# A change to a kernel

A Trainium2 kernel in raw Bass. Each change is traced through the code before it is run; then its result is given, and at the end why.

## The inputs

From the reference program:

~~~python
kernel_name = 'mk_vit_tower_d1_tok_img1024_r4_b172aa'
~~~

The reference program's inputs, by name, type and shape:

~~~text
x: float32 [8, 256, 256, 1]
L0_tok_Wa: float32 [1024, 1]
L0_tok_ba: float32 [1]
L0_tok_Wd1: float32 [3072, 3]
L0_tok_bd1: float32 [3]
L0_tok_Wd2: float32 [12288, 3]
L0_tok_bd2: float32 [3]
L0_tok_Wd3: float32 [49152, 3]
L0_tok_bd3: float32 [3]
L0_attn_A: float32 [64]
L0_attn_Wb: float32 [256, 64]
L0_attn_bb: float32 [64]
L0_attn_Wc: float32 [64, 256]
L0_attn_bc: float32 [256]
L0_attn_Wd: float32 [256, 256]
L0_attn_bd: float32 [256]
L0_attn_Wdelta: float32 [256, 64]
L0_attn_bdelta: float32 [64]
L0_ffn_clip_x: float32 [1]
L0_ffn_clip_down: float32 [1]
L0_ffn_w_gate: float32 [704, 256]
L0_ffn_w_up: float32 [704, 256]
L0_ffn_w_down: float32 [256, 704]
~~~

## The kernel

This version passes the check below. Parts that the changes do not touch are left out, as marked.

~~~python
from contextlib import ExitStack
import concourse.bass as bass
from concourse import mybir
def build_tower(nc, x, dot_weights, mixer_weights, channel_params, row_params, gate_rows, up_rows, down_rows, out):
    fp32, bf16, i16 = mybir.dt.float32, mybir.dt.bfloat16, mybir.dt.int16
    ALU, ACT, AX = mybir.AluOpType, mybir.ActivationFunctionType, mybir.AxisListType
    ABSMAX = bass.bass_isa.ReduceOp.absmax
    P = 128
    IMAGES, T, C, _ = x.shape
    HALVES = 2
    B = IMAGES // HALVES
    S = P // B
    R = T // S
    CH = C // P
    HID = P // 2
    INTER = down_rows.shape[2] - HID
    NT = INTER // P
    REST = INTER - NT * P
    TILES = NT + 1
    BLK = 512
    NBLK = HALVES * P * R // BLK
    TPB = BLK // P
    PAIR = B // 2 * T
    QMAX = 127.0
    EPS = 1e-5
    NW = 10
    A_, V_, H_, D_ = range(4)
    REF_ORDER = (H_, V_, D_)
    with ExitStack() as ctx:
        def sb(name, shape, dt=fp32):
            return ctx.enter_context(nc.sbuf_tensor(name, shape, dt))
        def sem(name):
            return ctx.enter_context(nc.semaphore(name))
        class Arena:
            def __init__(self, name, floats):
                self.tensor, self.floats, self.at = sb(name, [P, floats]), floats, 0
            def take(self, shape, dt=fp32, size=4):
# ... lines 38 to 47 left out
                sizes = dict(zip(names, shape[1:]))
                return v.rearrange(f"p ({' '.join(names)}) -> p {' '.join(names)}", **sizes) if len(names) > 1 else v
            def clear(self):
                self.at = 0
# ... lines 52 to 54 left out
        state_mem = Arena("state_mem", (7 * HALVES + 4 + 2 * HALVES) * PAIR)
# ... lines 56 to 136 left out
        diag = sb("diag", [P, CH, P])
        dn_row = sb("dn_row", [P, C])
        out_row = sb("out_row", [P, C])
        sig = sb("sig", [P, 3, 2])
        xmax = sb("xmax", [P, 3])
# ... lines 142 to 148 left out
        xq = state_mem.take([P, HALVES, R, C], bf16, 2)
        xqT = state_mem.take([P, NBLK, CH, BLK], bf16, 2)
        NU = NBLK * NT + NBLK // 2
        SIL, UPS = 5, 2
        silu = state_mem.take([P, SIL, BLK])
        early.clear()
        act = early.take([P, NU, BLK])
        amax = sb("amax", [P, NU // 2])
        amaxg = sb("amaxg", [P, NU // 2])
        amax1 = sb("amax1", [P, 1])
        ascale = sb("ascale", [P, 1])
        ainv = sb("ainv", [P, 1])
        raw.clear()
        act_i = raw.take([P, NU, BLK], i16, 2)
        up_s = raw.take([P, UPS, BLK])
        middle.clear()
        act_q = middle.take([P, NU, BLK], bf16, 2)
        WARM = (14, 20, 31, 6)
        NPAIR = HALVES * R // 2
        state_mem.clear()
        scaled = state_mem.take([P, 4, 2 * C])
        early.clear()
        res = early.take([P, NPAIR, 2 * C])
        bank = [ctx.enter_context(nc.psum_tensor(f"bank{n}", [P, 512], fp32)) for n in range(8)]
        OWN = [4, 0]
        def own(half, k):
            return bank[OWN[half] + k]
        def xq_bank(k, c):
            n = 6 + c if k == 0 else 6 + (k + 1) % 2
            at = 0 if k == 0 else c * BLK
            return bank[n][:, :].bitcast(bf16)[:, at:at + BLK]
        def down_bank(n, i):
            return bank[0 if (n, i) == (NPAIR - 1, 1) else n]
        x_in = [sem(f"x_in{n}") for n in range(3)]
        wT_in = sem("wT_in")
# ... lines 184 to 187 left out
        dve_seq, act_seq = sem("dve_seq"), sem("act_seq")
# ... lines 189 to 191 left out
        dots_done, part_ready, logits_done = sem("dots_done"), sem("part_ready"), sem("logits_done")
        z_ready, ez_ready, wts_ready, v_ready = sem("z_ready"), sem("ez_ready"), sem("wts_ready"), sem("v_ready")
        var_ready, rstd_ready, nmr_ready = sem("var_ready"), sem("rstd_ready"), sem("nmr_ready")
        xn_ready, xn_late_ready, xnT_psum, xnT_ready = sem("xn_ready"), sem("xn_late_ready"), sem("xnT_psum"), sem("xnT_ready")
        proj_done, relu_ready, sp_ready = sem("proj_done"), sem("relu_ready"), sem("sp_ready")
        delta_ready, rate_ready, bbar_ready = sem("delta_ready"), sem("rate_ready"), sem("bbar_ready")
        alog_ready, edn_ready, eup_ready, hT_ready = sem("alog_ready"), sem("edn_ready"), sem("eup_ready"), sem("hT_ready")
        mix_done, mix_added, bias3_ready = sem("mix_done"), sem("mix_added"), sem("bias3_ready")
        acol_a, acol_b, acol_ready = sem("acol_a"), sem("acol_b"), sem("acol_ready")
        winv_ready, wi_ready, wq_ready = sem("winv_ready"), sem("wi_ready"), sem("wq_ready")
        wqT_psum, wqT_ready = sem("wqT_psum"), sem("wqT_ready")
        diag_ready, dn_psum = sem("diag_ready"), sem("dn_psum")
        clip_e = sem("clip_e")
        xmax_ready, gmax_ready, xinv_ready = sem("xmax_ready"), sem("gmax_ready"), sem("xinv_ready")
        xqi_ready, gscale_ready = sem("xqi_ready"), sem("gscale_ready")
        xq_ready, xqT_psum, xqT_ready = sem("xq_ready"), sem("xqT_psum"), sem("xqT_ready")
        gate_done, up_done, silu_ready, act_ready = sem("gate_done"), sem("up_done"), sem("silu_ready"), sem("act_ready")
        amax_ready, amaxg_ready, ainv_ready = sem("amax_ready"), sem("amaxg_ready"), sem("ainv_ready")
        xqT_dve_ready, up_out, pool_act_ready = sem("xqT_dve_ready"), sem("up_out"), sem("pool_act_ready")
        acti_ready, actq_ready = sem("acti_ready"), sem("actq_ready")
        down_done, scaled_ready, res_ready = sem("down_done"), sem("scaled_ready"), sem("res_ready")
        dve_res_ready, stored = sem("dve_res_ready"), sem("stored")
        class Steps:
            def __init__(self, engine, semaphore):
                self.engine, self.semaphore, self.n = engine, semaphore, 0
            def mark(self, instruction):
                self.n += 1
                instruction.then_inc(self.semaphore, 1)
                return self.n
            def wait(self, n):
                self.engine.wait_ge(self.semaphore, n)
            def link(self, instruction):
                self.wait(self.mark(instruction))
        units = []
        for k in range(NBLK):
            units += [(t, k, None) for t in range(NT)]
            if k % 2:
                units.append((NT, k - 1, k))
        unit_of = {}
        for u, (t, k0, k1) in enumerate(units):
            unit_of[t, k0] = u
            if k1 is not None:
                unit_of[t, k1] = u
        UNITS_BY_BLOCK = [sum(1 for _, k0, k1 in units if max(k0, k1 or 0) <= k) for k in range(NBLK)]
        QUANT_ORDER, BLOCK_DONE = [], {}
        for k in range(NBLK):
            if k % 2 == 0:
                QUANT_ORDER.append(unit_of[NT, k])
            QUANT_ORDER += [unit_of[t, k] for t in range(NT)]
            BLOCK_DONE[k] = len(QUANT_ORDER)
        ROUND_ON_DVE = QUANT_ORDER[0:6:2] + QUANT_ORDER[6::3]
        POOL_PAIRS = (0, 1, 2, 3, 4)
        POOL_UNITS = (1, 3, 5, 7, 9, 11, 13, 15, 17, 19)
        def pool_units(n):
            return sum(1 for u in range(n) if u in POOL_UNITS)
        def dve_units(n):
            return n - pool_units(n)
        block = ctx.enter_context(nc.Block())
        @block.sync
        def _(sp_eng):
            xv = x.rearrange("(h b) (s r) c o -> h (b s) r (c o)", h=HALVES, s=S)
            sp_eng.dma_start(xt[:, 0, 0:R // 2, :], xv[0][:, 0:R // 2, :]).then_inc(x_in[0], 16)
            sp_eng.dma_start(xt[:, 0, R // 2:R, :], xv[0][:, R // 2:R, :]).then_inc(x_in[1], 16)
            sp_eng.dma_start(wT[:, :], dot_weights).then_inc(wT_in, 16)
            sp_eng.dma_start(xt[:, 1, :, :], xv[1]).then_inc(x_in[2], 16)
            sp_eng.dma_start(rows_in[:, :], row_params).then_inc(rows_sem, 16)
            sp_eng.dma_start(cols[:, :], channel_params).then_inc(col_in, 16)
            sp_eng.dma_start(wg_f[:, :, :], gate_rows).then_inc(gate_in, 16)
            sp_eng.dma_start(wu_f[:, :, :], up_rows).then_inc(up_in, 16)
            sp_eng.dma_start(wdn_f[:, :, :], down_rows).then_inc(down_in, 16)
            sp_eng.dma_start(mixer_w[:, :], mixer_weights).then_inc(mixer_in, 16)
            ov = out.rearrange("(h b) (s q r) c -> h q (b s) (r c)", h=HALVES, s=S, r=2)
            on_dve = 0
            for n in range(NPAIR):
                for cut in ((slice(0, 2 * C),) if n < NPAIR - 1 else (slice(0, C), slice(C, 2 * C))):
                    if n in POOL_PAIRS:
                        sp_eng.wait_ge(res_ready, POOL_PAIRS.index(n) + 1)
                    else:
                        on_dve += 1
                        sp_eng.wait_ge(dve_res_ready, on_dve)
                    sp_eng.dma_start(ov[n // (R // 2)][n % (R // 2)][:, cut], res[:, n, cut]).then_inc(stored, 16)
            sp_eng.wait_ge(stored, 16 * (NPAIR + 1))
        @block.gpsimd
        def _(pool):
            seq = Steps(pool, pool_seq)
            seq.mark(nc.gpsimd.memset(ident[:, :], 0.0))
            seq.link(nc.gpsimd.memset(ones[:, :], 1.0))
            nc.gpsimd.affine_select(out=ident[:, :], in_=ident[:, :], compare_op=ALU.not_equal, fill=1.0, base=0,
                                    pattern=[[-1, P]], channel_multiplier=1).then_inc(ident_ready, 1)
            seq.link(nc.gpsimd.affine_select(out=same_image[:, :], in_=ones[:, :], compare_op=ALU.is_ge, fill=0.0,
                                             base=0, pattern=[[-S, B], [0, S]], channel_multiplier=1))
            nc.gpsimd.affine_select(out=same_image[:, :], in_=same_image[:, :], compare_op=ALU.is_ge, fill=0.0,
                                    base=S - 1, pattern=[[S, B], [0, S]], channel_multiplier=-1).then_inc(pool_seq, 1)
            seq.n += 1
            seq.link(nc.gpsimd.memset(strip_mask[:, :, :], 0.0))
            for level, (lo, hi) in enumerate(((0, 3), (3, 6), (6, NW))):
                for b in range(B):
                    step = seq.mark(nc.gpsimd.affine_select(
                        out=strip_mask[:, lo:hi, :], in_=strip_mask[:, lo:hi, :], compare_op=ALU.not_equal,
                        fill=0.5 ** (level + 1), base=-S * b, pattern=[[0, hi - lo], [-1, S]], channel_multiplier=1))
                    seq.wait(step)
            seq.mark(nc.gpsimd.memset(minus_half[:, :], -0.5))
            for k, scale in enumerate((0.25, 0.0625, 0.015625, 0.015625)):
                seq.mark(nc.gpsimd.memset(level_scale[:, k:k + 1], scale))
            seq.mark(nc.gpsimd.memset(ones3[:, :], 1.0))
            seq.link(nc.gpsimd.memset(restart[:, :], 1.0))
            seq.link(nc.gpsimd.memset(restart[:, 0:PAIR:T], 0.0))
# ... lines 299 to 312 left out
            for k in range(3):
                seq.link(nc.gpsimd.tensor_scalar(bsel[:, k, :], bpart[:, k, :], row_of3[:, k:k + 1], None, ALU.mult))
            seq.link(nc.gpsimd.tensor_tensor(bsel[:, 0, :], bsel[:, 0, :], bsel[:, 1, :], ALU.add))
            nc.gpsimd.tensor_tensor(bias3[:, :], bsel[:, 0, :], bsel[:, 2, :], ALU.add).then_inc(bias3_ready, 1)
            def inverse_std(n):
                norm, half = divmod(n, HALVES)
                pool.wait_ge(var_ready, n + 1)
                nc.gpsimd.tensor_tensor(rstd[:, norm, half, :], var[:, norm, half, :], minus_half[:, :],
                                        ALU.pow).then_inc(rstd_ready, 1)
# ... lines 322 to 324 left out
            nc.gpsimd.partition_all_reduce(gmax[:, :], xmax[:, :], P, ABSMAX).then_inc(gmax_ready, 1)
            for m, u in enumerate(POOL_UNITS):
                pool.wait_ge(silu_ready, u + 1)
                pool.wait_ge(up_out, m + 1)
                nc.gpsimd.tensor_tensor(act[:, u, :], up_s[:, m % UPS, :], silu[:, u % SIL, :],
                                        ALU.mult).then_inc(pool_act_ready, 1)
            pool.wait_ge(amax_ready, NU // 2)
            nc.gpsimd.partition_all_reduce(amaxg[:, :], amax[:, :], P, ABSMAX).then_inc(amaxg_ready, 1)
            for n in POOL_PAIRS:
                half, g = divmod(n, R // 2)
                pool.wait_ge(scaled_ready, POOL_PAIRS.index(n) + 1)
                nc.gpsimd.tensor_tensor(res[:, n, :], scaled[:, n % 4, :],
                                        h[:, half, 2 * g:2 * g + 2, :].rearrange("p r c -> p (r c)"),
                                        ALU.add).then_inc(res_ready, 1)
        @block.tensor
        def _(pe):
            def transpose(dst, src, eye):
                return nc.tensor.transpose(dst, src, eye)
            def keep_warm(count, into):
                for _ in range(count):
                    nc.tensor.matmul(into[:, :], ident16[:, :], restart[:, 0:PAIR // 2].bitcast(bf16), start=True, stop=True)
            def bands_transposed(half):
                pieces = [band[0][:, half, b, r * P:(r + 1) * P] for b in REF_ORDER for r in range(4)]
                pieces += [band[1][:, half, b, :] for b in REF_ORDER]
                pieces += [band[2][:, half, :, :].rearrange("p b n -> p (b n)")]
                for n, piece in enumerate(pieces):
                    if n == 0:
                        pe.wait_ge(bands[half], 1)
# ... lines 353 to 359 left out
            def dots(half):
                lg = own(half, 0)
                pe.wait_ge(wT_in, 16)
                for b in range(3):
                    pe.wait_ge(bT_ready[half], b + 1)
                    for r in range(4):
                        nc.tensor.matmul(lg[:, 0:3 * S], bandT[:, half, 4 * b + r, :],
                                         wT1[:, b, :, r::4], start=(b + r == 0), stop=(b == 2 and r == 3))
                pe.wait_ge(bT_ready[half], 4)
                for b in range(3):
# ... lines 370 to 373 left out
            def logits(half):
                if half == 0:
                    pe.wait_ge(rows_sem, 16)
                    pe.wait_ge(consts, 1)
                pe.wait_ge(part_ready, half + 1)
                lz = own(half, 0)[:, NW * S:NW * S + NW]
                nc.tensor.matmul(lz, same_image[:, :], part[:, half, :], start=True, stop=False)
                nc.tensor.matmul(lz, ones[0:1, :], bias10, start=False, stop=True).then_inc(logits_done, 1)
            def ffn_weights_transposed():
                for n in range(36):
# ... lines 384 to 390 left out
                    if kind < 2:
                        src = (wg_q, wu_q)[kind][:, t, c * P:(c + 1) * P]
                    else:
                        src = wdn_q[:, c, t * P:(t + 1) * P]
                    dst = own(0, n // 8 % 4)[:, :].bitcast(bf16)[:, (n % 8) * P:(n % 8 + 1) * P]
# ... lines 396 to 404 left out
            def xn_transposed(half, g):
                for c in range(CH):
                    for i in range(4):
                        r = 4 * g + i
                        if half == 1 and r >= R - 2:
                            pe.wait_ge(xn_late_ready, r - R + 3)
                        else:
                            pe.wait_ge(xn_ready, half * R + r + 1)
                        last = transpose(own(half, 2 * g + c)[:, i * P:(i + 1) * P],
                                         xn[:, half, r, c * P:(c + 1) * P], ident[:, :])
                    last.then_inc(xnT_psum, 1)
            def projections(half):
                if half == 0:
                    pe.wait_ge(mixer_in, 16)
                pe.wait_ge(xnT_ready, 4 * half + 4)
                for k, w in enumerate((wdel_t, wb_t)):
                    for pair in range(2):
                        for c in range(CH):
                            last = nc.tensor.matmul(own(half, k)[pair * HID:(pair + 1) * HID, :], w[:, c, :],
                                                    xnT[:, half, c, pair * PAIR:(pair + 1) * PAIR],
                                                    start=(c == 0), stop=(c == CH - 1))
                    last.then_inc(proj_done, 1)
            MIX = [2, 3, 0, 1]
            def mix_direct(half, banks):
                for n in banks:
                    if n == 2:
                        pe.wait_ge(relu_ready, half + 1)
                    if n == 3:
                        pe.wait_ge(bbar_ready, half + 1)
                    for i in range(2):
                        for c in range(CH):
                            nc.tensor.matmul(own(half, MIX[n])[:, i * C:(i + 1) * C], xnT[:, half, c, 2 * n + i::R],
                                             wd_t[:, c, :], start=(i == 0 and c == 0), stop=False,
                                             skip_group_check=True)
            def mix_state(half, banks):
# ... lines 440 to 451 left out
            def xq_transposed(k):
# ... lines 453 to 459 left out
                for c in range(CH):
                    dst = xq_bank(k, c)
                    for i in range(TPB):
                        half, r = divmod(k * TPB + i, R)
                        last = transpose(dst[:, i * P:(i + 1) * P],
                                         xq[:, half, r, c * P:(c + 1) * P], ident16[:, :])
                    if c == CH - 1 or k == 0:
                        last.then_inc(xqT_psum, 1)
            def gate_up(u):
# ... lines 469 to 474 left out
                for kind, done in ((0, gate_done), (1, up_done)):
                    if u >= 3:
                        if kind == 0:
                            pe.wait_ge(silu_ready, u - 2)
                        elif u - 3 in POOL_UNITS:
                            pe.wait_ge(up_out, pool_units(u - 2))
                        else:
                            pe.wait_ge(act_ready, dve_units(u - 2))
                    dst = bank[2 * (u % 3) + kind]
                    for n, k in enumerate((k0,) if k1 is None else (k0, k1)):
                        for c in range(CH):
                            w = wqT[:, 12 * kind + 2 * t + c, :]
                            if k1 is None:
                                last = nc.tensor.matmul(dst[:, :], w, xqT[:, k, c, :], start=(c == 0), stop=(c == CH - 1))
                            else:
                                last = nc.tensor.matmul(dst[n * REST:(n + 1) * REST, :], w[:, 0:REST],
                                                        xqT[:, k, c, :], start=(c == 0), stop=(c == CH - 1))
                    last.then_inc(done, 1)
            wdT = wqT[:, 24:36, :].rearrange("p (t c) n -> p t (c n)", c=CH)
            def down_tile(n, i, t, start, stop):
                k = 2 * n // TPB
                q = (2 * n + i) % TPB
                rows = slice(0, P) if t < NT else slice((k % 2) * REST, (k % 2 + 1) * REST)
                return nc.tensor.matmul(down_bank(n, i)[:, i * C:(i + 1) * C],
                                        act_q[rows, unit_of[t, k], q * P:(q + 1) * P], wdT[rows, t, :],
                                        start=start, stop=stop, skip_group_check=True)
            def down_first_block():
                for m, t in enumerate((NT, *range(NT))):
                    pe.wait_ge(actq_ready, m + 1)
                    for n in range(TPB // 2):
                        for i in range(2):
                            last = down_tile(n, i, t, start=(m == 0 and i == 0), stop=(m == NT))
                        if m == NT:
                            last.then_inc(down_done, 1)
            def down(n):
                pe.wait_ge(actq_ready, BLOCK_DONE[2 * n // TPB])
                for i in range(2):
                    if (n, i) == (NPAIR - 1, 1):
                        pe.wait_ge(scaled_ready, 1)
                    for t in range(TILES):
                        last = down_tile(n, i, t, start=(t == 0), stop=(t == NT))
                    if i == 1 or n == NPAIR - 1:
                        last.then_inc(down_done, 1)
            pe.wait_ge(ident_ready, 1)
            pe.wait_ge(x_in[0], 16)
# ... lines 520 to 545 left out
            xq_transposed(0)
            for k in range(NBLK):
                first = UNITS_BY_BLOCK[k - 1] if k else 0
                for u in range(first, UNITS_BY_BLOCK[k]):
                    if u == first + 2 and k + 1 < NBLK:
                        xq_transposed(k + 1)
                    gate_up(u)
            keep_warm(WARM[2], bank[7])
            down_first_block()
            for n in range(TPB // 2, NPAIR):
                down(n)
        @block.scalar
        def _(sc):
            seq = Steps(sc, act_seq)
            def coefficients():
                sc.wait_ge(col_in, 16)
                seq.mark(nc.scalar.activation(acol[:, 3:4], cols[:, 0:1], ACT.Relu))
                seq.link(nc.scalar.activation(acol[:, 0:1], cols[:, 0:1], ACT.Abs))
                seq.link(nc.scalar.activation(acol[:, 1:2], acol[:, 0:1], ACT.Exp, scale=-1.0))
                nc.scalar.activation(sig[:, 0, :], cols[:, 3:5], ACT.Exp, scale=-1.0).then_inc(clip_e, 1)
                nc.scalar.activation(acol[:, 2:3], acol[:, 1:2], ACT.Ln, bias=1.0).then_inc(acol_a, 1)
            def bands_out(half, groups):
                for g in groups:
                    sc.wait_ge(bT_psum[half], g + 1)
                    nc.scalar.activation(bandT[:, half, 4 * g:4 * g + 4, :].rearrange("p n q -> p (n q)"),
                                         own(half, g)[:, :], ACT.Copy).then_inc(bT_ready[half], 1)
            def softmax_exp(half):
                sc.wait_ge(z_ready, half + 1)
                nc.scalar.activation(ez[:, half, :], zc[:, half, :], ACT.Exp).then_inc(ez_ready, 1)
            def scale_vertical(half):
                sc.wait_ge(wts_ready, half + 1)
                for n in (2, 1, 0):
                    nc.scalar.activation(vband[n][:, half, :], band[n][:, half, V_, :], ACT.Copy,
                                         scale=wts[:, half, 3 * n + 1:3 * n + 2]).then_inc(v_ready, 1)
            def quantise_weights(kind):
                if kind == 0:
                    sc.wait_ge(winv_ready, 1)
                if kind < 2:
                    for t in range(TILES):
                        last = nc.scalar.activation((wg_i, wu_i)[kind][:, t, :], (wg_f, wu_f)[kind][:, t, :], ACT.Copy,
                                                    scale=winv[:, kind, t:t + 1])
                else:
                    for c in range(CH):
                        last = nc.scalar.activation(wdn_i[:, c, :], wdn_f[:, c, :], ACT.Copy, scale=winv[:, 2, c:c + 1])
                last.then_inc(wi_ready, 1)
            def ffn_weights_out(groups):
                for g in groups:
                    n = min(8, 36 - 8 * g)
                    sc.wait_ge(wqT_psum, g + 1)
                    nc.scalar.activation(wqT[:, 8 * g:8 * g + n, :].rearrange("p n q -> p (n q)"),
                                         own(0, g % 4)[:, :].bitcast(bf16)[:, 0:n * P], ACT.Copy).then_inc(wqT_ready, 1)
                if 4 in groups:
                    sc.wait_ge(dn_psum, 1)
                    nc.scalar.activation(dn_row[:, :], own(0, 1)[:, 0:C], ACT.Copy).then_inc(wqT_ready, 1)
            def normalise(norm, half, rows):
                sc.wait_ge(nmr_ready, norm * HALVES + half + 1)
                for r in rows:
                    nc.scalar.activation(xn[:, half, r, :], h[:, half, r, :], ACT.Identity,
                                         bias=nmr[:, norm, half, r:r + 1],
                                         scale=rstd[:, norm, half, r:r + 1]).then_inc(xn_ready, 1)
            def xn_out(half):
                for g in range(2):
                    for c in range(CH):
                        k = 2 * g + c
                        sc.wait_ge(xnT_psum, 4 * half + k + 1)
                        dst = xnT[:, half, c, :].rearrange("p (q r) -> p r q", r=R)[:, 4 * g:4 * g + 4, :]
                        nc.scalar.activation(dst, own(half, k)[:, :].rearrange("p (r q) -> p r q", r=4),
                                             ACT.Copy).then_inc(xnT_ready, 1)
            def softplus(half):
                sc.wait_ge(proj_done, 2 * half + 1)
                step = seq.mark(nc.scalar.activation(za[:, half, :], own(half, 0)[:, :], ACT.Abs, bias=cols[:, 2:3]))
                nc.scalar.activation(relu[:, half, :], own(half, 0)[:, :], ACT.Relu, bias=cols[:, 2:3]).then_inc(relu_ready, 1)
                seq.wait(step)
                seq.link(nc.scalar.activation(za[:, half, :], za[:, half, :], ACT.Exp, scale=-1.0))
                nc.scalar.activation(sp[:, half, :], za[:, half, :], ACT.Ln, bias=1.0).then_inc(sp_ready, 1)
            def decay_rate(half):
                sc.wait_ge(delta_ready, half + 1)
                if half == 0:
                    sc.wait_ge(acol_ready, 1)
                nc.scalar.activation(rate[:, :], delta[:, :], ACT.Copy, scale=acol[:, 4:5]).then_inc(rate_ready, 1)
            def decays(half):
                sc.wait_ge(alog_ready, half + 1)
                v = lambda t: t[:, half, :].rearrange("p (a t) -> p a t", t=T)
                nc.scalar.activation(v(edn)[:, :, 1:T], v(alog)[:, :, 0:T - 1], ACT.Exp, scale=-1.0).then_inc(edn_ready, 1)
                nc.scalar.activation(eup[:, half, :], alog[:, half, :], ACT.Exp).then_inc(eup_ready, 1)
# ... lines 631 to 658 left out
            def xq_out(k):
                sc.wait_ge(xqT_psum, k + 2)
                nc.scalar.activation(xqT[:, k, :, :].rearrange("p c t -> p (c t)"),
                                     bank[6 + (k + 1) % 2][:, :].bitcast(bf16), ACT.Copy).then_inc(xqT_ready, 1)
            sc.wait_ge(xinv_ready, 1)
            nc.scalar.activation(xq_i[:, 0, TPB:R, :], xn[:, 0, TPB:R, :], ACT.Copy, scale=xinv[:, :]).then_inc(xqi_ready, 1)
            sc.wait_ge(xqT_psum, 1)
            nc.scalar.activation(xqT[:, 0, 0, :], xq_bank(0, 0), ACT.Copy).then_inc(xqT_ready, 1)
            sc.wait_ge(gscale_ready, 1)
            for u, (t, k0, k1) in enumerate(units):
                if u - 2 in UNITS_BY_BLOCK[0:2]:
                    xq_out(2 + UNITS_BY_BLOCK.index(u - 2))
                sc.wait_ge(gate_done, u + 1)
                if u >= SIL:
                    if u - SIL in POOL_UNITS:
                        sc.wait_ge(pool_act_ready, pool_units(u - SIL + 1))
                    else:
                        sc.wait_ge(act_ready, dve_units(u - SIL + 1))
                nc.scalar.activation(silu[:, u % SIL, :], bank[2 * (u % 3)][:, :], ACT.Silu,
# ... lines 678 to 685 left out
            sc.wait_ge(ainv_ready, 1)
            for u in QUANT_ORDER:
                if u not in ROUND_ON_DVE:
                    nc.scalar.activation(act_i[:, u, :], act[:, u, :], ACT.Copy, scale=ainv[:, :]).then_inc(acti_ready, 1)
        @block.vector
        def _(dve):
            seq = Steps(dve, dve_seq)
            tt, ts, stt = nc.vector.tensor_tensor, nc.vector.tensor_scalar, nc.vector.scalar_tensor_tensor
            def analyse_level(n, half):
                rows, width = R >> n, C >> (n + 1)
                lh = lohi[n]
                if n == 0:
                    src = xt[:, half, :, :]
                    for q in range(2 if half == 0 else 1):
                        dve.wait_ge(x_in[q if half == 0 else 2], 16)
                        rr = slice(q * R // 2, (q + 1) * R // 2) if half == 0 else slice(0, R)
                        tt(lh[:, 0, rr, :], src[:, rr, 0::2], src[:, rr, 1::2], ALU.add)
                        step = seq.mark(tt(lh[:, 1, rr, :], src[:, rr, 0::2], src[:, rr, 1::2], ALU.subtract))
                else:
                    src = band[n - 1][:, half, A_, :].rearrange("p (r c) -> p r c", r=rows)
                    tt(lh[:, 0, :, :], src[:, :, 0::2], src[:, :, 1::2], ALU.add)
                    step = seq.mark(tt(lh[:, 1, :, :], src[:, :, 0::2], src[:, :, 1::2], ALU.subtract))
                seq.wait(step)
                dst = band[n][:, half, :, :].rearrange("p b (r c) -> p b r c", c=width)
                for op, lo in ((ALU.subtract, H_), (ALU.add, A_)):
# ... lines 711 to 714 left out
            def own_strips(half):
                if half == 0:
                    dve.wait_ge(consts, 1)
                    nc.vector.tensor_copy(ident16[:, :], ident[:, :])
                dve.wait_ge(dots_done, half + 1)
                seq.link(tt(picked[:, half, :, :].rearrange("p j s -> p (j s)"), own(half, 0)[:, 0:NW * S],
                            strip_mask[:, :, :].rearrange("p j s -> p (j s)"), ALU.mult))
                nc.vector.tensor_reduce(part[:, half, :], picked[:, half, :, :], AX.X, ALU.add).then_inc(part_ready, 1)
            def shifted_logits(half):
                dve.wait_ge(logits_done, half + 1)
                lz = own(half, 0)[:, NW * S:NW * S + NW]
                l9 = lz[:, 0:9].rearrange("p (l j) -> p l j", j=3)
                seq.mark(ts(zc[:, half, 9:10], lz[:, 9:10], -1.0, None, ALU.mult))
                seq.link(nc.vector.tensor_reduce(top[:, half, :], l9, AX.X, ALU.max))
                tt(zc[:, half, 0:9].rearrange("p (l j) -> p l j", j=3), l9,
                   top[:, half, :].unsqueeze(2).to_broadcast([P, 3, 3]), ALU.subtract).then_inc(z_ready, 1)
            def band_weights(half):
                dve.wait_ge(ez_ready, half + 1)
                e9 = ez[:, half, 0:9].rearrange("p (l j) -> p l j", j=3)
                seq.mark(ts(den[:, half, 3:4], ez[:, half, 9:10], 1.0, None, ALU.add))
                seq.link(nc.vector.tensor_reduce(den[:, half, 0:3], e9, AX.X, ALU.add))
                seq.link(nc.vector.reciprocal(rden[:, half, :], den[:, half, :]))
                seq.link(tt(rscl[:, half, :], rden[:, half, :], level_scale[:, :], ALU.mult))
                tt(wts[:, half, :].rearrange("p (l j) -> p l j", j=3), e9,
                   rscl[:, half, 0:3].unsqueeze(2).to_broadcast([P, 3, 3]), ALU.mult).then_inc(wts_ready, 1)
                dve.wait_ge(wts_ready, half + 1)
                seq.mark(ts(avg3[:, half, :], band[2][:, half, A_, :], rscl[:, half, 3:4], None, ALU.mult))
                seq.link(ts(wneg[:, half, :], wts[:, half, :], -1.0, None, ALU.mult))
            def synthesise_level(n, half):
                width = C >> (n + 1)
                bandv = band[n][:, half, :, :].rearrange("p b (r c) -> p b r c", c=width)
                avg = rec[n + 1] if n < 2 else avg3[:, half, :].unsqueeze(1)
                dst = syn[n]
                vert = vband[n][:, half, :].rearrange("p (r c) -> p r c", c=width)
                for odd, w in enumerate((wts, wneg)):
                    stt(dst[:, 0, odd::2, :], bandv[:, H_, :, :], w[:, half, 3 * n:3 * n + 1], avg, ALU.mult, ALU.add)
                dve.wait_ge(v_ready, 3 * half + 3 - n)
                for odd, w in enumerate((wts, wneg)):
                    step = seq.mark(stt(dst[:, 1, odd::2, :], bandv[:, D_, :, :], w[:, half, 3 * n + 2:3 * n + 3], vert,
                                        ALU.mult, ALU.add))
                seq.wait(step)
                full = rec[n] if n else h[:, half, :, :]
                tt(full[:, :, 0::2], dst[:, 0, :, :], dst[:, 1, :, :], ALU.add)
                seq.link(tt(full[:, :, 1::2], dst[:, 0, :, :], dst[:, 1, :, :], ALU.subtract))
            def moments(norm, half, n):
                return seq.mark(nc.vector.bn_stats(stats[:, norm, half, 2 * n:2 * n + 2, :].rearrange("p r k -> p (r k)"),
                                                   h[:, half, 2 * n:2 * n + 2, :].rearrange("p r c -> p c r")))
            def variances(norm, half, step):
                seq.wait(step)
                ts(var[:, norm, half, :], stats[:, norm, half, :, 2], 1.0 / C, EPS, ALU.mult, ALU.add).then_inc(var_ready, 1)
            def centre(norm, half):
                dve.wait_ge(rstd_ready, norm * HALVES + half + 1)
                stt(nmr[:, norm, half, :], stats[:, norm, half, :, 1], -1.0, rstd[:, norm, half, :],
                    ALU.mult, ALU.mult).then_inc(nmr_ready, 1)
            def normalise_rows(norm, rows):
                dve.wait_ge(nmr_ready, norm * HALVES + 2)
                for r in rows:
                    ts(xn[:, 1, r, :], h[:, 1, r, :], rstd[:, norm, 1, r:r + 1], nmr[:, norm, 1, r:r + 1], ALU.mult,
                       ALU.add).then_inc(xn_late_ready, 1)
            def small_coefficients():
                dve.wait_ge(acol_a, 1)
                seq.link(tt(acol[:, 4:5], acol[:, 2:3], acol[:, 3:4], ALU.add))
                ts(acol[:, 4:5], acol[:, 4:5], -1.0, None, ALU.mult).then_inc(acol_ready, 1)
                dve.wait_ge(clip_e, 1)
                seq.link(ts(sig[:, 1, :], sig[:, 0, :], 1.0, None, ALU.add))
                seq.link(nc.vector.reciprocal(sig[:, 2, :], sig[:, 1, :]))
                seq.link(ts(sig[:, 2, :], sig[:, 2, :], 1.0 / QMAX, None, ALU.mult))
            def weight_maxima(kind):
                if kind < 2:
                    dve.wait_ge((gate_in, up_in)[kind], 16)
                    src = (wg_f, wu_f)[kind][:, :, :]
                    dst = wabs[:, kind, :]
                else:
                    dve.wait_ge(down_in, 16)
                    src, dst = wdn_f[:, :, 0:INTER], wabs[:, 2, 0:CH]
                return seq.mark(nc.vector.tensor_reduce(dst, src, AX.X, ALU.max, apply_absolute_value=True))
            def weight_scales(step):
                seq.wait(step)
                for kind, n in ((0, TILES), (1, TILES), (2, CH)):
                    step = seq.mark(ts(wscale[:, kind, 0:n], wabs[:, kind, 0:n], 1.0 / QMAX, None, ALU.mult))
                seq.wait(step)
                for kind, n in ((0, TILES), (1, TILES), (2, CH)):
                    last = nc.vector.reciprocal(winv[:, kind, 0:n], wscale[:, kind, 0:n])
                last.then_inc(winv_ready, 1)
                for c in range(CH):
                    last = ts(diag[:, c, :], ident[:, :], wscale[:, 2, c:c + 1], None, ALU.mult)
                last.then_inc(diag_ready, 1)
            def clamp_weights(kind):
                dve.wait_ge(wi_ready, kind + 1)
                src, dst = ((wg_i, wg_q), (wu_i, wu_q), (wdn_i, wdn_q))[kind]
                ts(dst[:, :, :], src[:, :, :], QMAX, -QMAX - 1.0, ALU.min, ALU.max).then_inc(wq_ready, 1)
            def state_inputs(half):
                dve.wait_ge(sp_ready, half + 1)
                dve.wait_ge(relu_ready, half + 1)
                tt(delta[:, :], relu[:, half, :], sp[:, half, :], ALU.add).then_inc(delta_ready, 1)
                dve.wait_ge(delta_ready, half + 1)
                dve.wait_ge(proj_done, 2 * half + 2)
                stt(bbar[:, half, :], own(half, 1)[:, :], cols[:, 1:2], delta[:, :],
                    ALU.add, ALU.mult).then_inc(bbar_ready, 1)
                dve.wait_ge(rate_ready, half + 1)
                seq.link(nc.vector.tensor_tensor_scan(csum[:, :], restart[:, :], rate[:, :], 0.0,
                                                      ALU.mult, ALU.add))
                ts(alog[:, half, :], csum[:, :], -20.0, 20.0, ALU.max, ALU.min).then_inc(alog_ready, 1)
            def state(half):
                dve.wait_ge(edn_ready, half + 1)
                dve.wait_ge(bbar_ready, half + 1)
                seq.link(tt(bsh[:, :], bbar[:, half, :], edn[:, half, :], ALU.mult))
                seq.link(nc.vector.tensor_tensor_scan(hs[:, :], restart[:, :], bsh[:, :], 0.0,
                                                      ALU.mult, ALU.add))
                dve.wait_ge(eup_ready, half + 1)
                tt(hT[:, half, :], eup[:, half, :], hs[:, :], ALU.mult).then_inc(hT_ready, 1)
            def add_mix(half, pairs):
                for n in pairs:
                    dve.wait_ge(mix_done, half * R // 2 + n + 1)
                    rows = h[:, half, 2 * n:2 * n + 2, :].rearrange("p r c -> p (r c)")
                    tt(rows, own(half, (2, 3, 0, 1)[n])[:, :], rows, ALU.add).then_inc(mix_added, 1)
                    dve.wait_ge(mix_added, half * R // 2 + n + 1)
                    step = moments(1, half, n)
                return step
            def maximum(half, k, rows):
                return nc.vector.tensor_reduce(xmax[:, k:k + 1], xn[:, half, rows, :].rearrange("p r c -> p (r c)"), AX.X,
                                               ALU.max, apply_absolute_value=True)
# ... lines 837 to 875 left out
            clamp_weights(2)
            add_mix(1, (0, 1))
            centre(1, 0)
            step = add_mix(1, (2, 3))
            variances(1, 1, step)
            dve.wait_ge(xn_ready, (HALVES + 1) * R - 2)
            maximum(0, 0, slice(0, R)).then_inc(xmax_ready, 1)
            centre(1, 1)
            normalise_rows(1, range(R // 2, R))
            dve.wait_ge(xn_late_ready, 2 + R // 2)
            maximum(1, 1, slice(R // 2, R)).then_inc(xmax_ready, 1)
            dve.wait_ge(xn_ready, (HALVES + 1) * R - 2 + R // 2)
            maximum(1, 2, slice(0, R // 2)).then_inc(xmax_ready, 1)
            dve.wait_ge(gmax_ready, 1)
            seq.link(tt(gmax1[:, :], gmax[:, 0:1], gmax[:, 1:2], ALU.max))
            seq.link(stt(xscale[:, :], gmax1[:, :], gmax[:, 2:3], sig[:, 2, 0:1], ALU.max, ALU.mult))
            nc.vector.reciprocal(xinv[:, :], xscale[:, :]).then_inc(xinv_ready, 1)
            dve.wait_ge(xinv_ready, 1)
            def quantise_input(k):
                half, g = divmod(k, R // TPB)
                rows = slice(g * TPB, (g + 1) * TPB)
                if k == 1:
                    dve.wait_ge(xqi_ready, 1)
                else:
                    seq.link(ts(xq_i[:, half, rows, :], xn[:, half, rows, :], xinv[:, 0:1], None, ALU.mult))
                ts(xq[:, half, rows, :], xq_i[:, half, rows, :], QMAX, -QMAX - 1.0, ALU.min, ALU.max).then_inc(xq_ready, 1)
            quantise_input(0)
            ts(gscale[:, :, :], wscale[:, 0:2, :], xscale[:, 0:1], None, ALU.mult).then_inc(gscale_ready, 1)
            quantise_input(1)
            dve.wait_ge(xqT_psum, 2)
            nc.vector.tensor_copy(xqT[:, 0, 1, :], xq_bank(0, 1)).then_inc(xqT_dve_ready, 1)
            dve.wait_ge(gscale_ready, 1)
            quantise_input(2)
            def pair_maximum(m):
                dve.wait_ge(act_ready, dve_units(2 * m + 2))
                if pool_units(2 * m + 2):
                    dve.wait_ge(pool_act_ready, pool_units(2 * m + 2))
                nc.vector.tensor_reduce(amax[:, m:m + 1], act[:, 2 * m:2 * m + 2, :].rearrange("p a t -> p (a t)"),
                                        AX.X, ALU.max, apply_absolute_value=True).then_inc(amax_ready, 1)
            for u, (t, k0, k1) in enumerate(units):
                if u not in POOL_UNITS:
                    dve.wait_ge(silu_ready, u + 1)
                    dve.wait_ge(up_done, u + 1)
                    stt(act[:, u, :], bank[2 * (u % 3) + 1][:, :], gscale[:, 1, t:t + 1], silu[:, u % SIL, :],
                        ALU.mult, ALU.mult).then_inc(act_ready, 1)
                if u == 0:
                    quantise_input(3)
                    dve.wait_ge(xqT_psum, 3)
                    nc.vector.tensor_copy(xqT[:, 1, :, :].rearrange("p c t -> p (c t)"),
                                          bank[6][:, :].bitcast(bf16)).then_inc(xqT_dve_ready, 1)
                if u % 2 == 0 and u >= 4:
                    pair_maximum(u // 2 - 2)
            for m in (NU // 2 - 2, NU // 2 - 1):
                pair_maximum(m)
            dve.wait_ge(amaxg_ready, 1)
            seq.link(nc.vector.tensor_reduce(amax1[:, :], amaxg[:, :], AX.X, ALU.max))
            seq.link(tt(ascale[:, :], amax1[:, :], sig[:, 2, 1:2], ALU.mult))
            nc.vector.reciprocal(ainv[:, :], ascale[:, :]).then_inc(ainv_ready, 1)
            dve.wait_ge(ainv_ready, 1)
            def clamp(u):
                ts(act_q[:, u, :], act_i[:, u, :], QMAX, -QMAX - 1.0, ALU.min, ALU.max).then_inc(actq_ready, 1)
            rounded, on_act, clamped = {}, 0, 0
            for m, u in enumerate(QUANT_ORDER + [None]):
                if u in ROUND_ON_DVE:
                    rounded[u] = seq.mark(ts(act_i[:, u, :], act[:, u, :], ainv[:, 0:1], None, ALU.mult))
                if m:
                    v = QUANT_ORDER[m - 1]
                    if v in rounded:
                        seq.wait(rounded[v])
                    else:
                        on_act += 1
                        dve.wait_ge(acti_ready, on_act)
                    clamp(v)
            seq.link(ts(out_row[:, :], dn_row[:, :], ascale[:, 0:1], None, ALU.mult))
            def residual(n, first, tiles):
                half, g = divmod(n, R // 2)
                cut = slice(first * C, (first + tiles) * C)
                rows = h[:, half, 2 * g:2 * g + 2, :].rearrange("p r c -> p (r c)")[:, cut]
                step = tt(scaled[:, n % 4, cut].rearrange("p (i c) -> p i c", i=tiles),
                          down_bank(n, first)[:, cut].rearrange("p (i c) -> p i c", i=tiles),
                          out_row[:, :].unsqueeze(1).to_broadcast([P, tiles, C]), ALU.mult)
                if n in POOL_PAIRS:
                    step.then_inc(scaled_ready, 1)
                else:
                    seq.link(step)
                    step = tt(res[:, n, cut], scaled[:, n % 4, cut], rows, ALU.add)
                    step.then_inc(dve_res_ready, 1)
            for n in range(NPAIR):
                dve.wait_ge(down_done, n + 1)
                if n >= 4 and n - 4 in POOL_PAIRS:
                    dve.wait_ge(res_ready, POOL_PAIRS.index(n - 4) + 1)
                if n < NPAIR - 1:
                    residual(n, 0, 2)
            residual(NPAIR - 1, 0, 1)
            dve.wait_ge(down_done, NPAIR + 1)
            residual(NPAIR - 1, 1, 1)
def laid_out(i):
    import numpy as np
    P, C, HID = 128, 256, 64
    w3, w2, w1 = (np.asarray(i[f"L0_tok_Wd{k}"]) for k in (3, 2, 1))
    level1 = w3.reshape(3, P, P, 3).transpose(2, 0, 3, 1).reshape(P, -1)
    level2 = w2.reshape(3, 32, P, 3).transpose(2, 0, 3, 1).reshape(P, -1)
    level3 = np.zeros((4, 32, 4, 32), np.float32)
    level3[0, :, 3, :] = np.asarray(i["L0_tok_Wa"]).reshape(32, 32).T
    for k, band in enumerate((2, 1, 3)):
        level3[band, :, 0:3, :] = w1.reshape(3, 32, 32, 3)[k].transpose(1, 2, 0)
    dot_weights = np.concatenate([level1, level2, level3.reshape(P, -1)], 1)
    def by_channel(w):
        return np.asarray(w).reshape(2, P, -1).transpose(1, 0, 2).reshape(P, -1)
    mixer_weights = np.concatenate([by_channel(i["L0_attn_Wdelta"]), by_channel(i["L0_attn_Wb"]),
                                    by_channel(i["L0_attn_Wd"]), np.tile(np.asarray(i["L0_attn_Wc"]), (2, 1))], 1)
    per_channel = [np.tile(np.asarray(i[n]), P // len(i[n]))
                   for n in ("L0_attn_A", "L0_attn_bb", "L0_attn_bdelta", "L0_ffn_clip_x", "L0_ffn_clip_down")]
    rows = [np.asarray(i[n]) for n in ("L0_attn_bc", "L0_attn_bd", "L0_tok_bd3", "L0_tok_bd2", "L0_tok_bd1", "L0_tok_ba")]
    def by_tile(w):
        w = np.asarray(w)
        return np.concatenate([w, w[-HID:]]).reshape(-1, P, C).transpose(1, 0, 2)
    down = np.asarray(i["L0_ffn_w_down"])
    down = np.concatenate([down, down[:, -HID:]], 1).reshape(2, P, -1).transpose(1, 0, 2)
    return {"x": np.asarray(i["x"]), "dot_weights": dot_weights, "mixer_weights": mixer_weights,
            "channel_params": np.stack(per_channel, 1), "row_params": np.tile(np.concatenate(rows), (3, 1)),
            "gate_rows": by_tile(i["L0_ffn_w_gate"]), "up_rows": by_tile(i["L0_ffn_w_up"]), "down_rows": down}
def kernel(**inputs):
    import numpy as np
    import concourse.bacc as bacc
    from concourse.bass_utils import run_bass_kernel_spmd
    nc = bacc.Bacc("TRN2", target_bir_lowering=False, num_devices=1)
    arrays, args = {}, []
    for name, a in laid_out(inputs).items():
        a = np.ascontiguousarray(a)
        arrays[f"in_{name}"] = a
        args.append(nc.dram_tensor(f"in_{name}", a.shape, mybir.dt.from_np(a.dtype), kind="ExternalInput").ap())
    shape = inputs["x"].shape[:3]
    args.append(nc.dram_tensor("out", shape, mybir.dt.float32, kind="ExternalOutput").ap())
    build_tower(nc, *args)
    return run_bass_kernel_spmd(nc, [arrays], core_ids=[0]).results[0]["out"]
~~~

## The check

Each version is built for the chip and then run in the instruction-level simulator with its race detector on. The run must end, and the outputs must be finite and agree with the reference within bounds. A version can fail by a data race, a semaphore race, a deadlock, NaN or inf, wrong values, a read of memory that it has not written, or a refusal by the build. The simulator fills memory that was never written with NaN and refuses most reads of bytes that still belong to an earlier tile.

## Change 1, to the kernel above

~~~diff
--- before.py
+++ after.py
@@ -239,8 +239,8 @@
                 QUANT_ORDER.append(unit_of[NT, k])
             QUANT_ORDER += [unit_of[t, k] for t in range(NT)]
             BLOCK_DONE[k] = len(QUANT_ORDER)
-        ROUND_ON_DVE = QUANT_ORDER[0:6:2] + QUANT_ORDER[6::3]
-        POOL_PAIRS = (0, 1, 2, 3, 4)
+        ROUND_ON_DVE = QUANT_ORDER[0:6:2] + QUANT_ORDER[7::5]
+        POOL_PAIRS = (0, 1, 2, 3, 4, 5)
         POOL_UNITS = (1, 3, 5, 7, 9, 11, 13, 15, 17, 19)
         def pool_units(n):
             return sum(1 for u in range(n) if u in POOL_UNITS)
@@ -923,10 +923,9 @@
                     dve.wait_ge(xqT_psum, 3)
                     nc.vector.tensor_copy(xqT[:, 1, :, :].rearrange("p c t -> p (c t)"),
                                           bank[6][:, :].bitcast(bf16)).then_inc(xqT_dve_ready, 1)
-                if u % 2 == 0 and u >= 4:
-                    pair_maximum(u // 2 - 2)
-            for m in (NU // 2 - 2, NU // 2 - 1):
-                pair_maximum(m)
+                if u % 2 and u >= 3:
+                    pair_maximum(u // 2 - 1)
+            pair_maximum(NU // 2 - 1)
             dve.wait_ge(amaxg_ready, 1)
             seq.link(nc.vector.tensor_reduce(amax1[:, :], amaxg[:, :], AX.X, ALU.max))
             seq.link(tt(ascale[:, :], amax1[:, :], sig[:, 2, 1:2], ALU.mult))
@@ -934,19 +933,6 @@
             dve.wait_ge(ainv_ready, 1)
             def clamp(u):
                 ts(act_q[:, u, :], act_i[:, u, :], QMAX, -QMAX - 1.0, ALU.min, ALU.max).then_inc(actq_ready, 1)
-            rounded, on_act, clamped = {}, 0, 0
-            for m, u in enumerate(QUANT_ORDER + [None]):
-                if u in ROUND_ON_DVE:
-                    rounded[u] = seq.mark(ts(act_i[:, u, :], act[:, u, :], ainv[:, 0:1], None, ALU.mult))
-                if m:
-                    v = QUANT_ORDER[m - 1]
-                    if v in rounded:
-                        seq.wait(rounded[v])
-                    else:
-                        on_act += 1
-                        dve.wait_ge(acti_ready, on_act)
-                    clamp(v)
-            seq.link(ts(out_row[:, :], dn_row[:, :], ascale[:, 0:1], None, ALU.mult))
             def residual(n, first, tiles):
                 half, g = divmod(n, R // 2)
                 cut = slice(first * C, (first + tiles) * C)
@@ -960,12 +946,34 @@
                     seq.link(step)
                     step = tt(res[:, n, cut], scaled[:, n % 4, cut], rows, ALU.add)
                     step.then_inc(dve_res_ready, 1)
-            for n in range(NPAIR):
-                dve.wait_ge(down_done, n + 1)
+            def slot_free(n):
                 if n >= 4 and n - 4 in POOL_PAIRS:
                     dve.wait_ge(res_ready, POOL_PAIRS.index(n - 4) + 1)
-                if n < NPAIR - 1:
-                    residual(n, 0, 2)
+            def scaled_pair(n):
+                dve.wait_ge(down_done, n + 1)
+                slot_free(n)
+                residual(n, 0, 2)
+            rounded, on_act = {}, 0
+            for m, u in enumerate(QUANT_ORDER + [None]):
+                if u in ROUND_ON_DVE:
+                    rounded[u] = seq.mark(ts(act_i[:, u, :], act[:, u, :], ainv[:, 0:1], None, ALU.mult))
+                if m:
+                    v = QUANT_ORDER[m - 1]
+                    if v in rounded:
+                        seq.wait(rounded[v])
+                    else:
+                        on_act += 1
+                        dve.wait_ge(acti_ready, on_act)
+                    clamp(v)
+                    if m == BLOCK_DONE[0]:
+                        seq.link(ts(out_row[:, :], dn_row[:, :], ascale[:, 0:1], None, ALU.mult))
+                    for n in range(TPB // 2):
+                        if m == BLOCK_DONE[NBLK - 2] + 2 * n:
+                            scaled_pair(n)
+            for n in range(TPB // 2, NPAIR - 1):
+                scaled_pair(n)
+            dve.wait_ge(down_done, NPAIR)
+            slot_free(NPAIR - 1)
             residual(NPAIR - 1, 0, 1)
             dve.wait_ge(down_done, NPAIR + 1)
             residual(NPAIR - 1, 1, 1)
~~~

### Trace

1. Hunks in order.
   - `ROUND_ON_DVE` takes `QUANT_ORDER[7::5]` in place of `[6::3]`: this decides which engine writes `act_i[u]`, and so the counts on `acti_ready` and `dve_seq`.
   - `POOL_PAIRS` gains 5: pair 5's add into `res` moves to Pool, touching `scaled_ready`, `res_ready` and `dve_res_ready`.
   - `pair_maximum` runs at odd `u >= 3` with `m = u // 2 - 1`, plus one tail call: `amax`, `amax_ready`, waits on `act_ready` and `pool_act_ready`.
   - The rounding loop moves below `residual`. `out_row` is formed at `m == BLOCK_DONE[0]`. Pairs 0 and 1 are scaled inside the loop, on `scaled`, bank 0, bank 1 and `down_done`.
   - The final loop is split into `slot_free`, `scaled_pair` and a tail for the last pair.

2. Sizes. The host layout gives C = 256, so CH = 2. `xn_transposed` covers rows `4 * g + i` and the 36 weight tiles are 12 per kind, so R = 8, TILES = 6, NT = 5, REST = 64. Then NBLK = 4, TPB = 4, NPAIR = 8, NU = 22. Units 0–4 are block 0, 5–9 block 1, 10 the shared one, 11–15 block 2, 16–20 block 3, 21 shared. `QUANT_ORDER` is 10,0,1,2,3,4 | 5..9 | 21,11..15 | 16..20, and `BLOCK_DONE` is 6, 11, 17, 22.

3. `ROUND_ON_DVE` now holds indices 0, 2, 4, 7, 12, 17, that is units 10, 1, 3, 6, 11, 16. ACT rounds the other 16 by `if u not in ROUND_ON_DVE`, in the same order in which DVE counts `on_act`, so the last DVE wait is for 16 and 16 increments exist. The ACT form is the same `ACT.Copy` to int16 with `scale=ainv`, already used for other units. Its reads of `act` follow `sc.wait_ge(ainv_ready, 1)`, which follows `amaxg_ready`, hence all 11 maxima and all writers of `act`.

4. Do the `rounded[v]` step numbers survive the added `seq.link` calls? At m = 6 `out_row` takes a step while no rounding is outstanding (index 4 was waited at m = 5). At m = 17 unit 16 is marked, then `scaled_pair(0)` runs; pair 0 is a Pool pair and uses `scaled_ready`, not `seq`. At m = 18 `seq.wait(rounded[16])` still names its own step. The numbering holds.

5. `pair_maximum` runs at u = 3 (m = 0), 5 (m = 1), ..., 21 (m = 9), then m = 10: eleven calls, matching Pool's `pool.wait_ge(amax_ready, NU // 2)` = 11. Each column of `amax` is written once.

6. Does the earlier call deadlock? At u it needs units through u − 2. For u = 3 that is `act_ready >= 1` and `pool_act_ready >= 1`; DVE has already issued units 0 and 2. Pool's unit 1 needs `silu_ready` 2 and `up_out` 1. The ACT lines that increment `up_out` are left out. PE's `pe.wait_ge(up_out, pool_units(u - 2))` in `gate_up(u)` needs unit u − 3 copied, so the copy cannot lag more than two units behind. Even with that lag, ACT at unit u needs `gate_done` u + 1, whose printed waits reach back only to units up to u − 3, which DVE has passed. At u = 7 and 13 ACT runs `xq_out(2)` and `xq_out(3)`, which need PE transposes of inputs DVE quantised by u = 0. At u = 21 DVE issues unit 21 first, then waits for 10 Pool units, the last being 19. None of these printed waits points forward. The left-out part of `gate_up` is not judged.

7. `out_row` at m = 6 reads `dn_row` and `ascale`. `ascale` was written under `seq.link`. `dn_row` was written by ACT in `ffn_weights_out`, well before the silu loop; DVE has waited on `silu_ready` and on `acti_ready` 3 (indices 1, 3, 5), later increments of that engine, which the Trainium skill's PSUM page describes as a strict FIFO queue. The write is followed by its own wait, eleven iterations before `residual(0)` reads it.

8. `scaled_pair(0)` at m = 17 waits for `down_done` 1. PE gets there with `actq_ready` 6 in `down_first_block`, whose tile order NT, 0..4 equals 10,0,1,2,3,4. DVE has issued 17 clamps. `scaled_pair(1)` at m = 19 needs `down_done` 2 from the same block. PE's later stops at 11, 17 and 22 do not stand ahead of these increments, so no cycle forms.

9. Could bank 0 collide with PE while DVE reads it during the loop? The increment sits on the last matmul into bank 0, and on a matmul itself. PE then writes bank 1, and banks 2 to 7. Bank 0 is rewritten only for pair 7's second half, behind `pe.wait_ge(scaled_ready, 1)`, which DVE raises on finishing the read. Bank 1 is not written again. ACT is in SBUF-to-SBUF rounding at this time.

10. The serious question is overlay: `res` is taken after `early.clear()` and lies on `act`. Both use 512 floats per index from the arena's start, so `res[n]` covers `act[n]`, n = 0..7. Pool can now write `res[0]` and `res[1]` while ACT still rounds. Units 0–7 sit at indices 1–8, all waited through `acti_ready` or `seq.wait` by m = 9. Pool's write follows `scaled_ready`, raised at m = 17 or later. The units still being rounded then are 16–20, floats 8192 and up, while `res` ends at 4096. Disjoint.

11. `scaled` covers the first 2048 floats of `state_mem`, where `xq_i` lay; `xq`, `xqT` and `silu` lay above them. The clamps that read `xq_i` raise `xq_ready`, for which PE waits before it transposes `xq`; `xq` and `xqT` are read by PE ahead of the first `down_done`; `silu` readers are covered by `act_ready` and `pool_act_ready`, waited before `ainv`. `act_i` and `act_q` are in `raw` and `middle`, so the rounding still going on does not touch these bytes.

12. Slots with six Pool pairs: n = 4, 5, 6, 7 wait for `res_ready` 1, 2, 3, 4, freeing slots 0–3. DVE raises `scaled_ready` six times and Pool waits for 1..6. Pair 5 on Pool is an SBUF add with no PSUM operand, hence legal. The sync queue waits for `res_ready` 1..6, then `dve_res_ready` 1 (pair 6), 2 and 3 (two halves of pair 7); DVE raises it 1 + 2 times.

13. `down_done` totals 2 + 5 + 2 = 9. `scaled_pair(2..6)` waits for 3..7, the tail for 8 and 9. `slot_free(7)` keeps the wait which the removed loop made. All removed waits reappear.

14. Nothing printed fails. The riskiest new access is Pool's early write of `res[0]` over `act[0]`, closed by `dve.wait_ge(acti_ready, on_act)` followed by `step.then_inc(scaled_ready, 1)`. Next is `pair_maximum` one unit nearer to the Pool product, closed by `pool_units(2 * m + 2)` naming only units through u − 2. The forecast is that the version passes.

Verdict before the run: it passes the check (chance of passing: 93 in 100).

### Result

The version passed the check.

## Why change 1 passed

A near version failed with a data race:

~~~text
RaceCondition: Single-core race (core 0)
WRITE(state_mem) without proper synchronization with prior op READ(state_mem) which is Pool instruction #71, but this WRITE is only synchronized with Pool instructions through #70.
Prior Instruction I-234 :  PL TensorTensor wait:S[scaled_ready]>=4 out=[dt.float32@early_set+1536:[[14208, 128], [1, 512]]] in=[dt.float32@state_mem_set+1536:[[11264, 128], [1, 512]], dt.float32@h0_set+1536:[[4096, 128], [1, 512]]] op=AluOpType.add  update:S[res_ready]++1
[cut]
~~~

From that version to this one:

~~~diff
--- before.py
+++ after.py
@@ -947,8 +947,10 @@
                     step = tt(res[:, n, cut], scaled[:, n % 4, cut], rows, ALU.add)
                     step.then_inc(dve_res_ready, 1)
+            def slot_free(n):
+                if n >= 4 and n - 4 in POOL_PAIRS:
+                    dve.wait_ge(res_ready, POOL_PAIRS.index(n - 4) + 1)
             def scaled_pair(n):
                 dve.wait_ge(down_done, n + 1)
-                if n >= 4 and n - 4 in POOL_PAIRS:
-                    dve.wait_ge(res_ready, POOL_PAIRS.index(n - 4) + 1)
+                slot_free(n)
                 residual(n, 0, 2)
             rounded, on_act = {}, 0
@@ -972,4 +974,5 @@
                 scaled_pair(n)
             dve.wait_ge(down_done, NPAIR)
+            slot_free(NPAIR - 1)
             residual(NPAIR - 1, 0, 1)
             dve.wait_ge(down_done, NPAIR + 1)
~~~

The easiest break is the last pair, which leaves the common loop. `residual(7, 0, 1)` writes `scaled[:, 7 % 4, ...]`, slot 3, which Pool reads for pair 3. The change keeps `slot_free(NPAIR - 1)` in front of it, and this waits for `res_ready` at `POOL_PAIRS.index(3) + 1` = 4. In the kernel before the change, the loop over all `range(NPAIR)` made that wait, because it stood outside `if n < NPAIR - 1`.

The near version had the wait only inside `scaled_pair`, which stops at pair 6. The message fits exactly. Pool instruction #71 waits for `scaled_ready` 4 and reads `state_mem` at 1536, which is slot 3 of 512 floats; its output at 1536 is `res` for pair 3. The write was synchronised only through #70, which fits pair 2's add, covered by pair 6's wait for `res_ready` 3. The message does not name the writer; likely it is `residual(NPAIR - 1, 0, 1)`.

The rule comes from the message and the code: a slot that another engine reads may be rewritten only after a wait that covers its last reader, such as a wait on that reader's increment. `down_done` orders PE before DVE, and says nothing about Pool's read of the slot. The simulator's pass does not settle a run on a chip, which was not run.

The trace in hindsight. The forecast was right. Steps 12 and 13 decided it: step 12 gives pairs 4 to 7 waits for `res_ready` 1 to 4, and step 13 names the tail's `slot_free(7)` as the kept wait. Recounted: `down_done` totals 2 + 5 + 2 = 9, and the maxima number ten in the loop plus one.

Step 6 rested partly on left-out `gate_up` and `up_out` lines, and said so; the result shows no deadlock in this run. Step 14 ranked the `res` over `act` overlay as riskiest, while the near version broke at the slot wait that step 13 had closed.

To carry over. When a loop over rotating buffer slots is split and its last trip is peeled off, check that every wait of the old loop body, the slot's release by the other engine above all, still stands before the peeled trip's first write.
